# A change to a kernel

A Trainium2 kernel in raw Bass. Each change is traced through the code before it is run; then its result is given, and at the end why.

## The inputs

From the reference program:

~~~python
kernel_name = 'mk_sandwich_d1_jaxref_r8_4d51bd'
~~~

The reference program's inputs, by name, type and shape:

~~~text
L0_attn_x: float32 [4, 512, 128]
L0_attn_Wq: float32 [128, 128]
L0_attn_Wk: float32 [128, 128]
L0_attn_Wv: float32 [128, 128]
L0_attn_Wo: float32 [128, 128]
L0_ffn_w_ln1: float32 [128]
L0_ffn_Wq: float32 [128, 1024]
L0_ffn_Wkva: float32 [128, 48]
L0_ffn_Wkvb: float32 [16, 512]
L0_ffn_Wo: float32 [1024, 128]
L0_ffn_w_ln2: float32 [128]
L0_ffn_Wgate: float32 [128, 8]
L0_ffn_expert_bias: float32 [8]
L0_ffn_Wg: float32 [8, 128, 64]
L0_ffn_Wu: float32 [8, 128, 64]
L0_ffn_Wd: float32 [8, 64, 128]
L0_ffn_sWg: float32 [1, 128, 64]
L0_ffn_sWu: float32 [1, 128, 64]
L0_ffn_sWd: float32 [1, 64, 128]
~~~

## The kernel

This version passes the check below. Parts that the changes do not touch are left out, as marked.

~~~python
from contextlib import ExitStack
import concourse.bass as bass
from concourse import mybir
F32 = mybir.dt.float32
F32R = mybir.dt.float32r
BF16 = mybir.dt.bfloat16
ALU = mybir.AluOpType
ACT = mybir.ActivationFunctionType
AX = mybir.AxisListType
P = 128
B, T, C = 4, 512, 128
NT = T // P
H = 16
G, HG = 4, 4
D1 = C // H
# ... lines 16 to 18 left out
E, I = 8, 64
EPS = 1e-5
MROW = 96
TWO_ONES = 1.0 + 0x3F80 / 2.0 ** 23
# ... lines 23 to 33 left out
    hh, k = 2 * (c // 5) + (c % 5) // 2, (c % 5) % 2
# ... lines 35 to 37 left out
LAYER = [PHASES[n // G][0] for n in range(NG)]
# ... lines 39 to 42 left out
def beside():
    def prep1(b, at):
        names = ("ln1", "ln1n", "x1T", "q1", "k1", "parts1", "parts1b", "store1")
        return [(*slot, name, b, 0) for slot, name in zip((*at[:4], at[3], *at[5:], at[-1]), names)]
    def row(b, *stages):
        out = []
        for (n, h), name, part in stages:
            out.append((n, h, name, b, part))
            if name in ("o1y", "lnb", "route"):
                out.append((*divmod(HG * n + h + 1, HG), name + "2", b, part))
        return out
    def experts(b, n, tight):
        k = 4 * n
        order = [("o2T", 0), ("o2y", 0), ("rms2", 0), ("x3T", 0), ("logit", 0), ("route", 0), ("shared", 0), ("pairA", 0),
                 ("pairA", 1), ("combT", 0), ("pairB", 0), ("pairA", 2), ("pairB", 1), ("pairA", 3), ("pairB", 2),
                 ("pairB", 3), ("y3", 0), ("fin", 0)]
        slots = ((1, 2, 4, 5, 6, 7, 7, 8, 9, 10, 11, 11, 12, 12, 13, 14, 14, 15) if tight else
                 (1, 2, 4, 5, 6, 7, 7, 8, 9, 10, 11, 12, 12, 13, 14, 14, 15, 17))
# ... lines 61 to 70 stand in the diff
    plan += [(1 + g, 0, "load1", 1, g) for g in range(G)]
    plan += [(part // HG, part % HG, "clear2", 0, part) for part in range(G + 1)]
    plan += prep1(2, ((1, 1), (1, 2), (1, 3), (2, 1), (2, 2), (2, 3), (3, 1)))
    plan += row(2, ((4, 3), "v1", 0), ((8, 2), "v1c", 0))
    plan += [(5 + g, 0, "load1", 2, g) for g in range(G)]
    plan += row(0, ((5, 0), "o1T", 0), ((5, 1), "o1y", 0), ((6, 0), "lna", 0), ((6, 2), "lna2", 0), ((7, 0), "lnb", 0),
                ((7, 1), "x2T", 0), ((7, 2), "kst", 0), ((7, 2), "latv", 0), ((7, 3), "qabs", 0), ((7, 3), "kst2", 0),
                ((8, 0), "qabs", 1), ((8, 0), "ropeA", 0), ((8, 0), "ropeA", 1), ((8, 1), "ropeB", 0), ((8, 2), "ropeB", 1),
                ((8, 2), "ropeA", 2), ((8, 2), "ropeA", 3), ((8, 3), "ropeB", 2), ((9, 0), "ropeB", 3), ((9, 1), "load2", 0), ((9, 3), "load2", 1), ((10, 2), "load2", 2),
                ((11, 2), "load2", 3))
    plan += prep1(3, ((9, 1), (9, 2), (9, 3), (10, 0), (10, 1), (10, 3), (11, 0)))
    plan += row(3, ((10, 2), "v1", 0), ((12, 2), "v1c", 0))
    plan += [(12, g, "load1", 3, g) for g in range(G)]
    plan += row(1, ((9, 1), "o1T", 0), ((9, 3), "o1y", 0), ((10, 2), "lna", 0), ((11, 0), "lna2", 0), ((11, 2), "lnb", 0),
                ((12, 0), "x2T", 0), ((12, 1), "kst", 0), ((12, 1), "latv", 0), ((12, 2), "qabs", 0),
                ((12, 3), "qabs", 1), ((12, 3), "kst2", 0), ((13, 0), "ropeA", 0), ((13, 0), "ropeA", 1), ((13, 1), "ropeB", 0), ((13, 2), "ropeB", 1),
                ((13, 2), "ropeA", 2), ((13, 2), "ropeA", 3), ((13, 3), "ropeB", 2), ((14, 0), "ropeB", 3), ((16, 3), "load2", 0), ((17, 0), "load2", 1),
                ((17, 1), "load2", 2), ((17, 2), "load2", 3))
    plan += row(2, ((13, 0), "o1T", 0), ((13, 1), "o1y", 0), ((14, 0), "lna", 0), ((14, 2), "lna2", 0), ((15, 0), "lnb", 0),
                ((15, 2), "x2T", 0), ((15, 3), "qabs", 0), ((16, 0), "qabs", 1), ((16, 1), "kst", 0),
                ((16, 2), "latv", 0), ((16, 2), "kst2", 0), ((17, 0), "ropeA", 0), ((17, 0), "ropeA", 1), ((17, 1), "ropeB", 0), ((17, 2), "ropeB", 1),
                ((17, 2), "ropeA", 2), ((17, 2), "ropeA", 3), ((17, 3), "ropeB", 2), ((18, 0), "ropeB", 3), ((21, 0), "load2", 0), ((22, 0), "load2", 1),
                ((23, 0), "load2", 2), ((24, 0), "load2", 3))
    plan += row(0, ((20, 0), "experts_in", 0))
    plan += row(0, ((18, 1), "o2T", 0), ((18, 2), "o2y", 0), ((19, 0), "rms2", 0), ((20, 1), "x3T", 0), ((20, 2), "logit", 0),
# ... lines 96 to 98 left out
    plan += row(3, ((21, 0), "o1T", 0), ((21, 1), "o1y", 0), ((21, 3), "lna", 0), ((22, 1), "lna2", 0), ((22, 3), "lnb", 0),
                ((23, 0), "x2T", 0), ((23, 1), "qabs", 0), ((23, 2), "qabs", 1), ((23, 2), "ropeA", 0), ((23, 2), "ropeA", 1), ((23, 3), "ropeB", 0), ((24, 0), "ropeB", 1),
                ((24, 0), "ropeA", 2), ((24, 0), "ropeA", 3), ((24, 1), "ropeB", 2),
                ((24, 1), "kst", 0), ((24, 2), "latv", 0), ((24, 2), "kst2", 0), ((24, 3), "ropeB", 3), ((25, 0), "load2", 0), ((26, 0), "load2", 1),
                ((27, 0), "load2", 2), ((28, 0), "load2", 3))
    plan += experts(1, 25, False)
    two = experts(2, 29, True)
    plan += [e for e in two if e[2] not in ("y3", "fin")]
    plan += row(3, ((33, 1), "o2T", 0), ((33, 1), "o2y", 0)) + row(2, ((33, 1), "y3", 0))
    plan += row(3, ((33, 1), "rms2", 0), ((33, 1), "x3T", 0), ((33, 1), "logit", 0)) + row(2, ((33, 1), "fin", 0))
    plan += [(33, 2, name, 3, part) for name, part in (
# ... lines 110 to 112 left out
    return sorted(plan, key=lambda e: (e[0], e[1]))
BESIDE = beside()
LAST = max(e[0] for e in BESIDE)
TAKES = {"turnmax": (1, 0, 0, 0), "x1T": (1, 0, 0, 0), "q1": (2, 0, 1, 0), "k1": (0, 0, 1, 0), "v1": (1, 0, 0, 0), "wprod": (2, 0, 0, 0),
         "wturn": (1, 0, 0, 0), "ln1": (0, 1, 0, 0), "ln1n": (0, 0, 0, 1), "o1T": (1, 0, 0, 0), "o1y": (1, 0, 0, 0), "o1y2": (0, 1, 0, 0),
         "lna2": (0, 1, 0, 0), "lnb": (0, 0, 0, 1), "x2T": (1, 0, 0, 0), "kst": (2, 0, 1, 0),
         "latv": (1, 0, 0, 0), "qabs": (1, 0, 0, 0), "ropeA": (2, 0, 1, 0), "ropeA2": (0, 0, 1, 0), "o2T": (2, 0, 0, 0), "o2y": (1, 1, 0, 0),
# ... lines 120 to 123 left out
for _, _, _stage, _b, _part in BESIDE:
    BANK0[_stage, _b, _part], NORM0[_stage, _b], JOB0[_stage, _b, _part], TILE0[_stage, _b] = _n
    if _stage in ("x1T", "x2T", "x3T"):
# ... lines 127 to 130 left out
for _u in range(_n[0]):
    _k = _u - BANK0["o2T", B - 1, 0]
    BANK.append(4 if _u == BANK0["y3", B - 1, 0] else 6 + _u % 2 if _k < 0 else (6, 7, 0, 1, 2, 3)[_k % 6])
# ... lines 134 to 137 left out
for _, _, _stage, _b, _part in BESIDE:
# ... lines 139 to 142 left out
for _, _, _stage, _b, _part in BESIDE:
    if _stage in ("qabs", "ropeB"):
        QTILE[_stage, _b, _part] = len(QTILE)
SCALE_OF, TURN_ORDER, _k = {}, {}, 0
for _, _, _stage, _b, _ in BESIDE:
    if _stage in ("ln1", "o1y2", "lna2", "o2y", "y3"):
        _k += 1
        SCALE_OF[{"ln1": "ln1n", "o1y2": "lna", "lna2": "lnb", "o2y": "rms2", "y3": "fin"}[_stage], _b] = _k
        _k += _stage == "lna2"
    if _stage in ("ln1n", "lnb", "rms2"):
        TURN_ORDER[_stage, _b] = len(TURN_ORDER)
ONT_AFTER, _k = {}, 0
for _, _, _stage, _b, _ in BESIDE:
# ... lines 156 to 158 left out
def block_program(nc, x, wqkv, wo1, wkva, wq_nope, wq_rope, wkvb, wo2, ln1w, ln2w, wgate, gbias, wgu, wgu_s, wd,
                  wd_s, ident, masks, rope1, ropek, ropeq, rank, expert_rows, out):
    with ExitStack() as ctx:
        def sb(name, shape, dt=F32):
            return ctx.enter_context(nc.sbuf_tensor(name, shape, dt))
        def sem(name):
            return ctx.enter_context(nc.semaphore(name))
        wqkv_sb = sb("wqkv_sb", [P, 3, C])
# ... lines 167 to 178 left out
        maskb = sb("maskb", [P, 2, P], BF16)
        rope1_sb = sb("rope1_sb", [P, 2, T])
# ... lines 181 to 185 left out
        xs = [sb(f"x{b}", [P, NT, C]) for b in range(B)]
# ... lines 187 to 189 left out
        mv = [sb(f"mv{k}", [P, NT, 2]) for k in range(4)]
        ve = [sb(f"ve{k}", [P, NT]) for k in range(4)]
        rstd = [sb(f"rstd{k}", [P, NT]) for k in range(4)]
        nmean = [sb(f"nmean{k}", [P, NT]) if k != 2 else None for k in range(4)]
# ... lines 194 to 200 left out
        QS1 = sb("QS1", [P, H, T], BF16)
        KS1 = sb("KS1", [P, H, T], BF16)
        V1 = sb("V1", [P, NT, H, 32])
        QC = sb("QC", [P, 2, 2, T], F32R)
        QS2 = sb("QS2", [P, H, T], F32R)
# ... lines 206 to 208 left out
        NM = sb("NM", [P, NT, H])
# ... lines 210 to 213 left out
        PG = sb("PG", [P, 2, UNITS, T])
        OT = sb("OT", [P, T])
        rec = sb("rec", [P, NT, HG])
        ON1 = sb("ON1", [P, NT, H * D1])
# ... lines 218 to 222 left out
        masks_sb = PG[:, 0, 8, 0:2 * P].rearrange("p (a b) -> p a b", a=2)
        erow_sb = pa_flat[:, 8 * T:9 * T].rearrange("p (a b) -> p a b", a=4)
        wkvb_sb = pa_flat[:, 9 * T:9 * T + H * LAT].rearrange("p (g h r) -> p g h r", g=G, h=HG)
        wco_t = pa_flat[:, 9 * T + H * LAT:9 * T + 2 * H * LAT].rearrange("p (a b) -> p a b", a=2)
# ... lines 227 to 230 left out
        k_flat = KS1[:].rearrange("p a t -> p (a t)").bitcast(F32)
# ... lines 232 to 244 left out
        hres = [sb("hres0", [P, NT, C])[:], room1[:, 3 * T:4 * T].rearrange("p (t c) -> p t c", t=NT),
                room1[:, 2 * T:3 * T].rearrange("p (t c) -> p t c", t=NT),
                k_flat[:, T:2 * T].rearrange("p (t c) -> p t c", t=NT)]
        scr_1 = nc.dram_tensor("scr_1", [B, 5, 2, P, T], BF16, kind="Internal")
        scr_2 = nc.dram_tensor("scr_2", [B, 6, 2, P, T], F32, kind="Internal")
        ps = ctx.enter_context(nc.psum_tensor("ps", [P, 8, T], F32))
# ... lines 251 to 256 stand in the diff
        score_fill, fill_read = sem("score_fill"), sem("fill_read")
        rec_ready = sem("rec_ready")
        m_step, m_copied = sem("m_step"), sem("m_copied")
        m_stacked = [sem(f"m_stacked{g}") for g in range(G)]
        st_ready, exp_done = sem("st_ready"), sem("exp_done")
        causal = sem("causal")
        pv, ot_ready, o_turned, on_ready = sem("pv"), sem("ot_ready"), sem("o_turned"), sem("on_ready")
        bank_full = sem("bank_full")
        bank_read = [sem(f"bank_read{k}") for k in range(8)]
        y_normed, yc_normed, hres_ready, scale_ready = sem("y_normed"), sem("yc_normed"), sem("hres_ready"), sem("scale_ready")
        var_ready, xn_ready, x1_ready = sem("var_ready"), sem("xn_ready"), sem("x1_ready")
        xT1_ready, xT2_ready, xT3_ready = sem("xT1_ready"), sem("xT2_ready"), sem("xT3_ready")
        terms_ready, whole_ready = sem("terms_ready"), [sem("whole_ready0"), sem("whole_ready1")]
        job_done = [sem("job_done0"), sem("job_done1")]
        high1, middle1, rest1, low1 = ([sem(f"{name}{k}") for k in range(2)] for name in ("high1", "middle1", "rest1", "low1"))
        blocks_zero = sem("blocks_zero")
        stored1 = sem("stored1")
        stack1_in = [sem(f"stack1_in{g}") for g in range(G)]
        vc_ready, v1_ready, v2_ready = sem("vc_ready"), sem("v1_ready"), sem("v2_ready")
        k_high, k_low = sem("k_high"), sem("k_low")
        ont_ready, y_ready = sem("ont_ready"), sem("y_ready")
        q_high, q_low = sem("q_high"), sem("q_low")
        q_stored = [sem("q_stored0"), sem("q_stored1")]
        stack2_in = [sem(f"stack2_in{g}") for g in range(G)]
        gate_in, gate_exp, comb_ready, ct_high, ct_low = (sem("gate_in"), sem("gate_exp"), sem("comb_ready"),
                                                          sem("ct_high"), sem("ct_low"))
        tanh_ready, gated, h_ready = sem("tanh_ready"), sem("gated"), sem("h_ready")
# ... lines 284 to 291 stand in the diff
                 (wgate_sb[:], wgate[:]), (gbias_sb[:], gbias[:]), (rank_sb[:], rank[:]))
        BLOCK_LOADS = []
        for h in range(HG):
            rows, heads = slice(NOPE * h, NOPE * h + NOPE), slice(G * h, G * h + G)
# ... lines 296 to 302 stand in the diff
            return bank_read[BANK[u]], USE[u] + 1
        def joined(j):
            return whole_ready[j % 2], j // 2 + 1
        def stream(engine_main, stages):
            for n in range(-3, LAST + 1):
                for hh in range(HG):
                    if n >= -2:
                        engine_main(n, hh)
                    for m, h, stage, b, part in BESIDE:
                        if (m, h) == (n, hh) and stage in stages:
                            stages[stage](b, part)
        block = ctx.enter_context(nc.Block())
        @block.sync
        def _(sp):
            x_seq = x.rearrange("(b n p) c -> b p n c", b=B, p=P)
            out_seq = out.rearrange("(b n p) c -> b p n c", b=B, p=P)
# ... lines 319 to 326 stand in the diff
                g = m % G
                sp.wait_ge(m_copied, m + 1)
                if LAYER[m] == 1:
                    sp.dma_start(QS1[MROW:MROW + 3, HG * g:HG * g + HG, :],
                                 MP[:, m % 2, 0:T // 2].bitcast(BF16)).then_inc(m_stacked[g], 16)
# ... lines 332 to 341 stand in the diff
                        sp.wait_ge(ready[k], b + 1)
                    for copy in ((a, 3 + a) if a < 2 else (a,)):
                        sp.dma_start(scr_1[b, copy].rearrange("k p t -> p k t"), halves[:, a]).then_inc(stored1, 16)
# ... lines 345 to 351 stand in the diff
                heads = slice(HG * g, HG * g + HG)
                first = 10 * b * P + HG * g
                rows = [[2 * H * T, 3 * D1], [0, 3], [1, HG * T]]
                sp.dma_start(QS1[0:72, heads, :], bass.AP(scr_1, first * T, rows)).then_inc(stack1_in[g], 16)
                rows = [[2 * H * T, 3 * D1], [2 * P * T, 3], [1, HG * T]]
                sp.dma_start(KS1[0:72, heads, :], bass.AP(scr_1, (first + H) * T, rows)).then_inc(stack1_in[g], 16)
            def store2(stage):
                def _(b, part):
                    c = QTILE[stage, b, part]
                    sp.wait_ge(q_low, c + 1)
                    tile = part if stage == "qabs" else 2 + part
                    sp.dma_start(scr_2[b, tile].rearrange("a p t -> p a t"), QC[:, c % 2, :, :].bitcast(F32))\
                      .then_inc(q_stored[c % 2], 16)
                return _
            def load2(b, g):
                pair = 2 * (g // 2)
                tiles = [QTILE["qabs", b, 0], QTILE["qabs", b, 1], QTILE["ropeB", b, pair], QTILE["ropeB", b, pair + 1]]
                for k in range(2):
                    sp.wait_ge(q_stored[k], 16 * max([c // 2 + 1 for c in tiles if c % 2 == k] + [1]))
                if b == 0:
                    sp.wait_ge(cleared, LAYER2)
                else:
                    sp.wait_ge(st_ready, UNITS * (first_group(2, b - 1) + g + 1))
                heads = slice(HG * g, HG * g + HG)
                for a in range(2):
                    for t in range(2):
                        sp.dma_start(QS2[DK2 * a + 8 * t:DK2 * a + 8 * t + 8, heads, :].bitcast(F32),
                                     scr_2[b, t, a].rearrange("(r h) t -> r h t", h=H)[:, heads, :])\
                          .then_inc(stack2_in[g], 16)
                    for odd in range(2):
                        rows = scr_2[b, 2 + pair + odd, a, 64 * (g % 2):64 * (g % 2) + 64]
                        sp.dma_start(QS2[DK2 * a + LAT + odd:DK2 * a + DK2:2, heads, :].bitcast(F32),
                                     rows.rearrange("(h i) t -> i h t", h=HG)).then_inc(stack2_in[g], 16)
            def experts_in(b, _):
                sp.wait_ge(st_ready, UNITS * (first_group(1, B - 1) + G))
                for dst, src in LATE_LOADS:
                    sp.dma_start(dst, src).then_inc(loaded_late, 16)
# ... lines 389 to 395 stand in the diff
        def _(pe):
            def products(dst, n, h, i, k):
                if LAYER[n] == 1:
                    pe.matmul(dst, QS1[0:MROW, h, P * i:P * i + P], KS1[0:MROW, h, 0:P * k], start=True, stop=False)
                else:
                    pe.matmul(dst, QS2[0:MROW, h, P * i:P * i + P], K1[0:MROW, SEQ[n] % 2, 0:P * k], start=True,
                              stop=False)
                return pe.matmul(dst[:, P * (k - 1):P * k], identb[:], maskb[:, 0, :], start=False, stop=True)
# ... lines 404 to 416 left out
            def scores_t1(dst, h, j):
                q0 = P * j
                return pe.matmul(dst, KS1[:, h, q0:q0 + P], QS1[:, h, q0:T], start=True, stop=True)
# ... lines 420 to 469 left out
            def main(n, hh):
                if hh == 0 and n + 2 < NG:
                    m = n + 2
                    if m == 0:
                        pe.wait_ge(consts_ready, CONSTS)
# ... lines 475 to 492 left out
            def turnmax(n, _):
                pe.wait_ge(m_step, MSTEPS[n + 1])
                dst = bank(BANK0["turnmax", n, 0])
# ... lines 496 to 503 left out
            def turn_tile(stage):
                def _(b, part):
                    u = BANK0[stage, b, part]
                    if u == 0:
                        pe.wait_ge(loaded_first, ALL_FIRST)
                    pe.wait_ge(xn_ready, TURN_OF.index(u) + 1)
                    dst = bank(u)
                    for t in range(NT):
                        mm = pe.transpose(dst[:, P * t:P * t + P], xn[:, t, :], ident_sb[:])
                    mm.then_inc(bank_full, 1)
                return _
            def project(u, w, xT, rows=P):
# ... lines 516 to 522 stand in the diff
                    project(BANK0["q1", b, 0] + k, wuv_sb[:, k, :], xT1)
            def v1(b, _):
                dst = bank(BANK0["v1", b, 0])
                for t in range(NT):
                    mm = pe.matmul(dst[:, P * t:P * t + P], xT1[:, P * t:P * t + P], wqkv_sb[:, 2, :], start=True, stop=True)
                mm.then_inc(bank_full, 1)
            def wprod(b, _):
                u = BANK0["wprod", 0, 0]
                pe.wait_ge(loaded, ALL_LOADED)
                for k, w in enumerate((wqn_sb, wo2_sb)):
                    dst = bank(u + k)
                    for g in range(G):
                        mm = pe.matmul(dst[:, 0:H * LAT].rearrange("c (h g r) -> c g h r", h=HG, g=G)[:, g], w[:, g, :],
                                       wkvb_sb[:, g], start=True, stop=True)
                    mm.then_inc(bank_full, 1)
            def wturn(b, _):
                u = BANK0["wturn", 0, 0]
# ... lines 540 to 571 left out
            def qabs(b, part):
                pe.wait_ge(xT2_ready, b + 1)
                project(BANK0["qabs", b, part], wabs_sb[:, part, :], xT2[:])
# ... lines 575 to 631 left out
            stream(main, dict(
                y3part=y3part, turnmax=turnmax, x1T=turn_tile("x1T"), q1=q1, v1=v1, wprod=wprod, wturn=wturn, o1T=o1T,
                o1y=outputs("o1y", lambda b: ONT_AFTER["o1T", b], [wo1_sb[:]]), x2T=turn_tile("x2T"), kst=kst, latv=latv,
                qabs=qabs, ropeA=ropeA, o2T=o2T,
# ... lines 636 to 638 left out
        def _(act):
            act.wait_ge(blocks_zero, 1)
            for dst, src in BLOCK_LOADS:
                act.dma_start(dst, src).then_inc(loaded, 16)
            def main(n, hh):
                if 0 <= n < NG:
                    u = n * UNITS + 5 * (hh // 2) + 2 * (hh % 2)
                    scale = (D1 if LAYER[n] == 1 else D2) ** -0.5
                    if hh == 0 and n >= 2:
                        act.wait_ge(pv, n - 1)
                    if n <= 1 and hh == 0:
                        act.wait_ge(consts_ready, WCO if n else CONSTS)
                    for k in range(2 + hh % 2):
                        act.wait_ge(st_ready, u + k + 1)
                        act.activation(PG[:, n % 2, unit_place(LAYER[n], (u + k) % UNITS), :], ps[:, ST0 + (u + k) % 3, :],
                                       ACT.Exp, scale=scale).then_inc(exp_done, 1)
# ... lines 655 to 662 left out
            def turnmax(m, _):
                if m >= 2:
                    act.wait_ge(m_stacked[(m - 2) % G], 16 * ((m - 2) // G + 1))
                src = full(BANK0["turnmax", m, 0])
# ... lines 667 to 669 left out
                else:
                    act.activation(MP[0:2 * HG, m % 2, :], src[0:2 * HG, :], ACT.Copy).then_inc(m_copied, 1)
                act.wait_ge(m_copied, m + 1)
                act.sem_inc(bank_read[bank_of(BANK0["turnmax", m, 0])], 1)
            def take(stage, dst, ready, scale=1.0):
                def _(b, part):
                    src = full(BANK0[stage, b, part])
                    act.activation(dst, src, ACT.Copy, scale=scale).then_inc(ready, 1)
                    act.wait_ge(ready, b + 1)
                    act.sem_inc(bank_read[bank_of(BANK0[stage, b, part])], 1)
                return _
            def parts1(b, _):
# ... lines 682 to 687 left out
            def parts1b(b, _):
# ... lines 689 to 692 left out
            def v1(b, _):
                src = full(BANK0["v1", b, 0])
                if b:
                    act.wait_ge(v1_ready, b)
                act.activation(vc[:].rearrange("p t c -> p (t c)"), src, ACT.Copy).then_inc(vc_ready, 1)
                act.wait_ge(vc_ready, b + 1)
                act.sem_inc(bank_read[bank_of(BANK0["v1", b, 0])], 1)
            def turned(stage):
                def _(b, part):
                    for a in range(TAKES[stage][0]):
                        u = BANK0[stage, b, 0] + a
                        src = full(u)
                        act.activation(ONT[:, a, :], src, ACT.Copy).then_inc(ont_ready, 1)
                        act.wait_ge(ont_ready, ONT_AFTER[stage, b] - TAKES[stage][0] + a + 1)
                        act.sem_inc(bank_read[bank_of(u)], 1)
# ... lines 708 to 716 left out
            def latv(b, _):
                src = full(BANK0["latv", b, 0])
# ... lines 719 to 722 left out
                act.activation(V2[:, b % 2, :, 0:LAT], src[:, 0:NT * LAT].rearrange("p (t r) -> p t r", t=NT), ACT.Copy)\
                   .then_inc(v2_ready, 1)
                act.wait_ge(v2_ready, b + 1)
                act.sem_inc(bank_read[bank_of(BANK0["latv", b, 0])], 1)
# ... lines 727 to 729 left out
            def qabs(b, part):
                c = QTILE["qabs", b, part]
                src = full(BANK0["qabs", b, part])
                slot_sent(c)
                act.activation(QC[:, c % 2, 0, :], src, ACT.Copy).then_inc(q_high, 1)
            def ropeB(b, part):
                c, j = QTILE["ropeB", b, part], JOB0["ropeA", b, part]
# ... lines 737 to 742 left out
            def o1y(b, _):
                u = BANK0["o1y", b, 0]
                src = full(u)
                if b:
                    act.wait_ge(x1_ready, b)
                act.activation(y_b[:].rearrange("p t c -> p (t c)"), src, ACT.Copy).then_inc(y_ready, 1)
                act.wait_ge(y_ready, b + 1)
                act.sem_inc(bank_read[bank_of(u)], 1)
            def affine(dst, src, scales, adds):
                for t in range(NT):
                    last = act.activation(dst[:, t, :], src[:, t, :], ACT.Identity, scale=scales[:, t:t + 1],
# ... lines 754 to 759 left out
            def ln1n(b, _):
                if b == 0:
                    return
                act.wait_ge(scale_ready, SCALE_OF["ln1n", b])
                tile_free("ln1n", b)
                affine(xn, xs[b], rstd[0], nmean[0]).then_inc(xn_ready, 1)
            def lna(b, _):
                act.wait_ge(scale_ready, SCALE_OF["lna", b])
                affine(y_b, y_b, rstd[1], nmean[1]).then_inc(y_normed, 1)
            def lnb(b, _):
                act.wait_ge(scale_ready, SCALE_OF["lnb", b] + 1)
                tile_free("lnb", b)
                affine(xn, xs[b], rstd_xn, nmean_xn).then_inc(xn_ready, 1)
            def lnb2(b, _):
                if b == 2:
                    act.wait_ge(stored1, STORED1 * B)
                affine(hres[b], xs[b], rstd[1], nmean[1]).then_inc(hres_ready, 1)
            def rms2(b, _):
                act.wait_ge(scale_ready, SCALE_OF["rms2", b])
                tile_free("rms2", b)
                affine(xn, hres[b], rstd[2], None).then_inc(xn_ready, 1)
            def fin(b, _):
                act.wait_ge(scale_ready, SCALE_OF["fin", b])
                affine(y_c, y_c, rstd[3], nmean[3]).then_inc(yc_normed, 1)
            def combT(b, _):
                src = full(BANK0["combT", b, 0])
                act.activation(CT[0:E, :], src[0:E, :], ACT.Copy).then_inc(ct_high, 1)
            def tanh(stage):
                def _(b, part):
                    k = 5 * b + (0 if stage == "shared" else part + 1)
                    rows = I if stage == "shared" else P
                    src = full(BANK0[stage, b, part])
                    if k >= 2:
                        act.wait_ge(gated, k - 1)
                    act.activation(sg[0:rows, k % 2, :], src[0:rows, :], ACT.Tanh, scale=0.5).then_inc(tanh_ready, 1)
                return _
            stream(main, dict(
                turnmax=turnmax, x1T=take("x1T", xT1, xT1_ready), v1=v1, parts1=parts1, parts1b=parts1b,
                o1T=turned("o1T"), o1y=o1y, ln1n=ln1n, lna=lna, lnb=lnb, lnb2=lnb2, rms2=rms2, fin=fin,
                x2T=take("x2T", xT2[:], xT2_ready, ln1w_sb[:]), kst2=kst2, latv=latv, qabs=qabs, ropeB=ropeB,
                o2T=turned("o2T"), x3T=take("x3T", xT3, xT3_ready, ln2w_sb[:]), logit=logit, combT=combT,
                shared=tanh("shared"), pairA=tanh("pairA")))
        @block.gpsimd
        def _(pool):
            steps = [0]
            def step(ins):
                steps[0] += 1
# ... lines 807 to 812 stand in the diff
                    pool.wait_ge(var_ready, NORM0[stage, b] + 1)
                    power(chain)
                    if stage == "o2y":
                        pool.sem_inc(scale_ready, 1)
                    else:
# ... lines 818 to 823 stand in the diff
            def lna2(b, _):
                scale("lna2", 1)(b, 0)
                k = SCALE_OF["lnb", b]
                pool.wait_ge(scale_ready, k)
                step(pool.tensor_tensor(sq[:], mv[1][:, :, 1], rstd[1][:], ALU.mult))
                step(pool.tensor_tensor(sq[:], sq[:], rstd[1][:], ALU.mult))
                step(pool.tensor_scalar(sq[:], sq[:], EPS, None, ALU.add))
                step(pool.tensor_tensor(sq[:], sq[:], half[:], ALU.pow))
                if b:
                    pool.wait_ge(xn_ready, TURN_ORDER["lnb", b - 1] + 1)
                pool.tensor_tensor(rstd_xn[:], rstd[1][:], sq[:], ALU.mult)
                pool.tensor_tensor(nmean_xn[:], nmean[1][:], sq[:], ALU.mult).then_inc(scale_ready, 1)
            def fin(b, _):
                pool.wait_ge(yc_normed, b + 1)
                pool.tensor_tensor(xs[b][:], xs[b][:], y_c, ALU.add).then_inc(out_ready, 1)
# ... lines 839 to 841 left out
            def clear2(_, part):
                if part < G:
                    clear(pool.memset(QS2[64:P, HG * part:HG * part + HG].bitcast(F32), 0.0), V1_ONES + 1 + part)
                else:
# ... lines 846 to 850 left out
                    clear(pool.memset(K1[MROW:P].bitcast(F32), 1.0), n + 5)
            def join_terms(stage, ops):
                def _(b, part):
                    j = JOB0[stage, b, part]
                    if stage == "k1" and b == 0:
                        return
                    pool.wait_ge(terms_ready, j + 1)
                    pool.tensor_tensor(whole[:, j % 2, :], terms[:, j % 2, 0, :], terms[:, j % 2, 1, :], ops[part % 2])\
                        .then_inc(whole_ready[j % 2], 1)
                return _
            def parts1(b, _):
                for k, stage in enumerate(("q1", "k1")):
# ... lines 863 to 866 left out
                    pool.tensor_tensor(terms[:, j, 0, :], whole[:, j, :], halves[:, 0, k, :], ALU.subtract).then_inc(rest1[k], 1)
            def parts1b(b, _):
                for k, stage in enumerate(("q1", "k1")):
# ... lines 870 to 873 left out
                    pool.tensor_tensor(halves[:, 2, k, :], terms[:, j, 0, :], halves[:, 1, k, :], ALU.subtract).then_inc(low1[k], 1)
                    pool.wait_ge(low1[k], b + 1)
                    pool.sem_inc(job_done[j], 1)
            def v1c(b, _):
# ... lines 878 to 880 left out
                pool.tensor_copy(V1[:, :, :, 0:D1], vc[:].rearrange("p t (h d) -> p t h d", h=H)).then_inc(v1_ready, 1)
            def ropeB(b, part):
                c, j = QTILE["ropeB", b, part], JOB0["ropeA", b, part] % 2
# ... lines 884 to 886 left out
                pool.tensor_tensor(QC[:, c % 2, 1, :], whole[:, j, :], QC[:, c % 2, 0, :].bitcast(F32), ALU.subtract)\
                    .then_inc(q_low, 1)
                pool.wait_ge(q_low, c + 1)
                pool.sem_inc(job_done[j], 1)
# ... lines 891 to 905 left out
            def main(n, hh):
                if hh == 0 and 1 <= n <= NG and LAYER[n - 1] == 1:
                    causal_blocks1(n - 1)
                if hh == 2 and 0 <= n < NG and LAYER[n] == 2:
                    causal_blocks2(n)
            clear(pool.memset(half[:], -0.5), HALF)
# ... lines 912 to 918 stand in the diff
        @block.vector
        def _(dve):
            steps = [0]
            def step(ins):
                steps[0] += 1
                ins.then_inc(dve_step, 1)
                dve.wait_ge(dve_step, steps[0])
            def moments(src, chain):
                for t in range(NT):
                    last = dve.bn_stats(stats[:, t, :], src[:, t, :])
                step(last)
                for t in range(NT):
# ... lines 931 to 938 stand in the diff
            def reduce_fill(n, k, src, dst):
                dve.wait_ge(score_fill, n * FILLS + k + 1)
                dve.tensor_reduce(dst, src, AX.X, ALU.max, negate=True).then_inc(fill_read, 1)
            def maximum(n, hh, i):
                h = HG * (n % G) + hh
                k = 2 * hh + hh // 2 + i
                bank = ps[:, (n * FILLS + k) % 2, :]
                src, dst = ((bank, NM[:, 3, h:h + 1]), (bank[:, 0:3 * P], NM[:, 2, h:h + 1]),
                            (bank.rearrange("p (a k) -> p a k", a=2), NM[:, 1, h - 1:h + 1]),
                            (bank.rearrange("p (a k) -> p a k", a=4), NM[:, 0, h - hh:h + 1]))[i]
                reduce_fill(n, k, src, dst)
            def split_max(n, i):
                m = NM[:, :, HG * (n % G):HG * (n % G) + HG]
                if i == 0:
                    dve.wait_ge(fill_read, (n + 1) * FILLS)
                    if n:
                        dve.wait_ge(bank_full, BANK0["turnmax", n - 1, 0] + 1)
                elif MSTEPS[n] + i < MSTEPS[n + 1]:
                    dve.wait_ge(m_step, MSTEPS[n] + i)
                if LAYER[n] == 1:
                    if i == 0:
                        dve.tensor_copy(MB[:, :, 0, :], m).then_inc(m_step, 1)
                    elif i == 1:
                        dve.tensor_tensor(MRest[:], m, MB[:, :, 0, :], ALU.subtract).then_inc(m_step, 1)
                    elif i == 2:
                        dve.tensor_copy(MB[:, :, 1, :], MRest[:]).then_inc(m_step, 1)
                    else:
                        dve.tensor_tensor(MB[:, :, 2, :], MRest[:], MB[:, :, 1, :], ALU.subtract).then_inc(m_step, 1)
                elif i == 0:
                    dve.tensor_copy(MF[:, :, 0, :], m).then_inc(m_step, 1)
                elif i == 1:
                    dve.tensor_tensor(MF[:, :, 1, :], m, MF[:, :, 0, :].bitcast(F32), ALU.subtract).then_inc(m_step, 1)
            def divide(n, i):
                w, on = (D1, ON1) if LAYER[n] == 1 else (LAT, ON2)
# ... lines 973 to 981 left out
                if n == first_group(2, 0):
                    dve.wait_ge(stored1, STORED1 * B)
                dve.tensor_tensor(on[:].rearrange("p t (h d) -> p t h d", h=H)[:, :, HG * (n % G):HG * (n % G) + HG, :],
                                  bank[:, :, :, 0:w], rec[:].unsqueeze(3).to_broadcast([P, NT, HG, w]), ALU.mult)\
# ... lines 986 to 995 left out
            def ln1(b, _):
                if b == 0:
                    dve.wait_ge(x0_loaded, 16)
                else:
                    dve.wait_ge(x_loaded, 16 * (B - 1))
                moments(xs[b], 0)
                layer_var(0)
# ... lines 1003 to 1015 stand in the diff
                    if j >= 2:
                        dve.wait_ge(job_done[j % 2], j // 2)
                    for k in range(2):
                        src = full(u + k)
                        last = dve.tensor_tensor(terms[:, j % 2, k, :], src, table[:, k, :], ALU.mult)
                        last.then_inc(bank_read[bank_of(u + k)], 1)
                    dve.wait_ge(*was_read(u + 1))
                    dve.sem_inc(terms_ready, 1)
                return _
            def rotation_of_pair(u, j, second, table):
                if j >= 2:
                    dve.wait_ge(job_done[j % 2], j // 2)
                for k in range(2):
                    bank = u + (1 - k if second else k)
                    last = dve.tensor_tensor(terms[:, j % 2, k, :], full(bank), table[:, k, :], ALU.mult)
                    if second:
                        last.then_inc(bank_read[bank_of(bank)], 1)
                if second:
                    dve.wait_ge(*was_read(u))
                    dve.sem_inc(terms_ready, 1)
                else:
# ... lines 1037 to 1043 stand in the diff
                rotation_of_pair(BANK0["q1", b, 0], j, True, rope1_sb)
                if b == 0:
                    dve.tensor_tensor(whole[:, j % 2, :], terms[:, j % 2, 0, :], terms[:, j % 2, 1, :], ALU.subtract)\
                       .then_inc(whole_ready[j % 2], 1)
            def parts1(b, _):
                if b == 0:
                    j = JOB0["k1", 0, 0] % 2
                    dve.wait_ge(high1[1], 1)
                    dve.tensor_tensor(terms[:, j, 0, :], whole[:, j, :], halves[:, 0, 1, :], ALU.subtract).then_inc(rest1[1], 1)
            def parts1b(b, _):
                if b == 0:
                    j = JOB0["k1", 0, 0] % 2
                    dve.wait_ge(middle1[1], 1)
                    dve.tensor_tensor(halves[:, 2, 1, :], terms[:, j, 0, :], halves[:, 1, 1, :], ALU.subtract).then_inc(low1[1], 1)
                    dve.wait_ge(low1[1], 1)
                    dve.sem_inc(job_done[j], 1)
            def ln1n(b, _):
                if b == 0:
                    dve.wait_ge(scale_ready, SCALE_OF["ln1n", 0])
                    for t in range(NT):
                        last = dve.tensor_scalar(xn[:, t, :], xs[0][:, t, :], rstd[0][:, t:t + 1], nmean[0][:, t:t + 1],
                                                 ALU.mult, ALU.add)
# ... lines 1066 to 1068 left out
            def wprod(b, _):
                dve.wait_ge(loaded, ALL_LOADED)
                dve.tensor_copy(erow[:], erow_sb).then_inc(consts_ready, 1)
                u = BANK0["wprod", 0, 0]
                dve.tensor_copy(wabs_sb[:].rearrange("p a b -> p (a b)").rearrange("p (r h) -> p r h", h=H),
                                full(u)[:, 0:H * LAT].rearrange("p (h r) -> p r h", h=H)).then_inc(bank_read[bank_of(u)], 1)
                dve.tensor_copy(wco_t.rearrange("p a b -> p (a b)"), full(u + 1)[:, 0:H * LAT])\
                   .then_inc(bank_read[bank_of(u + 1)], 1)
            def wturn(b, _):
                u = BANK0["wturn", 0, 0]
                dve.tensor_copy(wco_sb[:].rearrange("p a b -> p (a b)"), full(u)[:, 0:2 * P]).then_inc(bank_read[bank_of(u)], 1)
                dve.wait_ge(*was_read(u))
                dve.sem_inc(consts_ready, 1)
# ... lines 1082 to 1087 left out
            def lna2(b, _):
                dve.wait_ge(x1_ready, b + 1)
                moments(xs[b], 1)
                layer_var(1)
            def kst2(b, _):
                j = JOB0["kst", b, 0]
                dve.wait_ge(k_high, b + 1)
                dve.tensor_tensor(K2[0:2 * DK2, b % 2, :], whole[0:2 * DK2, j % 2, :],
                                  K1[0:2 * DK2, b % 2, :].bitcast(F32), ALU.subtract).then_inc(k_low, 1)
                dve.wait_ge(k_low, b + 1)
                dve.sem_inc(job_done[j % 2], 1)
            def qabs(b, part):
                u, c = BANK0["qabs", b, part], QTILE["qabs", b, part]
# ... lines 1101 to 1103 left out
                dve.tensor_tensor(QC[:, c % 2, 1, :], full(u), QC[:, c % 2, 0, :].bitcast(F32), ALU.subtract)\
                   .then_inc(q_low, 1)
                dve.wait_ge(q_low, c + 1)
                dve.sem_inc(bank_read[bank_of(u)], 1)
            def o2y(b, _):
                u = BANK0["o2y", b, 0]
                dve.wait_ge(hres_ready, b + 1)
                dve.tensor_tensor(hres[b], hres[b], full(u).rearrange("p (t c) -> p t c", t=NT), ALU.add)\
# ... lines 1112 to 1114 left out
                step(dve.tensor_tensor(sums[:], mv[2][:, :, 0], mv[2][:, :, 0], ALU.mult))
                dve.scalar_tensor_tensor(out=ve[2][:], in0=sums[:], scalar=EPS, in1=mv[2][:, :, 1], op0=ALU.add,
                                         op1=ALU.add).then_inc(var_ready, 1)
            def wide(v):
                return v.unsqueeze(2).to_broadcast([P, NT, E])
            def logit(b, _):
                u = BANK0["logit", b, 0]
                dve.tensor_tensor(lg, full(u)[:, 0:NT * E].rearrange("p (t e) -> p t e", t=NT),
                                  gbias_sb[:].unsqueeze(1).to_broadcast([P, NT, E]), ALU.add).then_inc(bank_read[bank_of(u)], 1)
                dve.wait_ge(*was_read(u))
                step(dve.tensor_reduce(mx, lg, AX.X, ALU.max))
                dve.tensor_tensor(key, lg, wide(mx), ALU.subtract).then_inc(gate_in, 1)
            def choose(prob, chosen):
                step(dve.tensor_reduce(mx, prob, AX.X, ALU.max))
                step(dve.tensor_tensor(eq, prob, wide(mx), ALU.is_ge))
                step(dve.tensor_tensor(key, eq, rank_sb[:], ALU.mult))
# ... lines 1131 to 1136 left out
            def route2(b, _):
# ... lines 1138 to 1142 left out
                dve.tensor_tensor(comb, s2, wide(sums[:]), ALU.mult).then_inc(comb_ready, 1)
            def combT(b, _):
# ... lines 1145 to 1149 left out
                dve.sem_inc(bank_read[bank_of(u)], 1)
            def gate(stage):
                def _(b, part):
                    u = BANK0[stage, b, part]
                    k = 5 * b + (0 if stage == "shared" else part + 1)
                    rows, row = (I, 4) if stage == "shared" else (P, part)
# ... lines 1156 to 1158 left out
                    dve.scalar_tensor_tensor(out=gs[0:rows, :], in0=sg[0:rows, k % 2, :], scalar=1.0,
                                             in1=full(u)[0:rows, :], op0=ALU.add, op1=ALU.mult).then_inc(gated, 1)
                    dve.wait_ge(gated, k + 1)
                    dve.sem_inc(bank_read[bank_of(u)], 1)
# ... lines 1163 to 1165 left out
                    if stage == "shared":
                        dve.wait_ge(*was_read(u + 1))
                        dve.sem_inc(h_ready, 1)
                return _
            def pairB(b, part):
# ... lines 1171 to 1173 left out
                dve.tensor_tensor(HH[:, part, :], HH[:, part, :], full(u), ALU.mult).then_inc(h_ready, 1)
                dve.wait_ge(h_ready, 5 * b + part + 2)
                dve.sem_inc(bank_read[bank_of(u)], 1)
# ... lines 1177 to 1186 left out
            dve.memset(KS1[64:P].bitcast(F32), 0.0).then_inc(consts_ready, 1)
            stream(main, dict(
                ln1=ln1, ln1n=ln1n, parts1=parts1, parts1b=parts1b, consts=consts, q1=q1, k1=k1, wprod=wprod, wturn=wturn,
# ... lines 1190 to 1192 left out
def _constants(np):
# ... lines 1194 to 1203 left out
    rope1 = np.stack([cos1[d % half1], np.where(d < half1, -1, 1)[:, None].astype(np.float32) * sin1[d % half1]], axis=1)
    rope1 = np.repeat(rope1, H, axis=0)
# ... lines 1206 to 1217 left out
    return dict(ident=ident, masks=masks, rope1=rope1, ropek=ropek, ropeq=ropeq, rank=rank, expert_rows=rows)
def _layouts(np, w):
# ... lines 1220 to 1223 left out
    wqkv = np.stack([wq[plain1].T, wq[turned1].T, wk[plain1].T, wk[turned1].T, a["L0_attn_Wv"].T], axis=1)
# ... lines 1225 to 1253 left out
~~~

## The check

Each version is built for the chip and then run in the instruction-level simulator with its race detector on. The run must end, and the outputs must be finite and agree with the reference within bounds. A version can fail by a data race, a semaphore race, a deadlock, NaN or inf, wrong values, a read of memory that it has not written, or a refusal by the build. The simulator fills memory that was never written with NaN and refuses most reads of bytes that still belong to an earlier tile.

## Change 1, to the kernel above

~~~diff
--- before.py
+++ after.py
@@ -61,10 +61,11 @@
         return row(b, *((divmod(k + s, HG), name, part) for s, (name, part) in zip(slots, order)))
     plan = [(n - 1, 1, "turnmax", n, 0) for n in range(NG)]
     pre = -3
-    plan += [(pre, 0, name, 0, 0) for name in ("ln1", "ln1n", "consts", "x1T", "q1", "k1", "parts1", "parts1b", "v1",
-                                                 "v1c", "store1")]
+    plan += [(pre, 0, name, b, 0) for name, b in (
+        ("ln1", 0), ("ln1n", 0), ("consts", 0), ("x1T", 0), ("q1", 0), ("k1", 0), ("ln1", 1), ("parts1", 0), ("ln1s", 1),
+        ("parts1b", 0), ("v1", 0), ("v1c", 0), ("store1", 0))]
     plan += [(pre, 0, "load1", 0, g) for g in range(G)]
-    plan += row(1, ((pre, 0), "ln1", 0), ((pre, 0), "ln1n", 0)) + row(0, ((pre, 0), "wprod", 0), ((pre, 0), "wturn", 0))
+    plan += row(1, ((pre, 0), "ln1n", 0)) + row(0, ((pre, 0), "wprod", 0), ((pre, 0), "wturn", 0))
     plan += [(pre, 0, name, 1, 0) for name in ("x1T", "q1", "k1")]
     plan += row(1, ((-2, 0), "v1", 0), ((-2, 0), "parts1", 0), ((-2, 2), "parts1b", 0), ((-2, 3), "store1", 0),
                 ((4, 2), "v1c", 0))
@@ -251,6 +252,7 @@
         ST0, BK_O = 2, 5
         loaded_first, loaded_qkv, loaded, x_loaded = sem("loaded_first"), sem("loaded_qkv"), sem("loaded"), sem("x_loaded")
         x0_loaded, wuv_ready = sem("x0_loaded"), sem("wuv_ready")
+        loaded_rope, ones_ready = sem("loaded_rope"), sem("ones_ready")
         loaded_late = sem("loaded_late")
         consts_ready, cleared = sem("consts_ready"), sem("cleared")
         dve_step, pool_step = sem("dve_step"), sem("pool_step")
@@ -284,8 +286,7 @@
         out_ready, out_sent = sem("out_ready"), sem("out_sent")
         odd_rows = ropeq.rearrange("(r two) k t -> r two k t", two=2)[:, 1]
         FIRST_LOADS = ((ident_sb[:], ident[:]), (masks_sb, masks[:]))
-        QKV_LOADS = [(wqkv_sb[:], wqkv[:, 0:5:2])]
-        QKV_LOADS += [(rope1_sb[2 * H * d + H * s:2 * H * d + H * s + H], rope1[H * d:H * d + H]) for d in range(D1 // 2) for s in range(2)]
+        ROPE_LOADS = [(rope1_sb[2 * H * d + H * s:2 * H * d + H * s + H], rope1[H * d:H * d + H]) for d in range(D1 // 2) for s in range(2)]
         LOADS = ((erow_sb, expert_rows[:]),
                  (wo1_sb[:], wo1[:]), (ln1w_sb[:], ln1w[:]), (wkva_sb[:], wkva[:]), (wqr_sb[:], wq_rope[:, 0]),
                  (ropek_sb[:], ropek[:]), (ropeq_sb[0:P // 2], odd_rows), (ropeq_sb[P // 2:P], odd_rows), (ln2w_sb[:], ln2w[:]),
@@ -296,7 +297,7 @@
             BLOCK_LOADS += [(wqn_sb[rows], wq_nope[:, heads]), (wo2_sb[rows], wo2[:, heads]), (wkvb_sb[rows, :, h, :], wkvb[:, heads])]
         LATE_LOADS = ((wgu_sb, wgu[:]), (wgus_sb, wgu_s[:]), (wd_sb, wd[:]), (wds_sb, wd_s[:]))
         STORED1 = 16 * 5
-        ALL_FIRST, ALL_QKV, ALL_LOADED = 16 * len(FIRST_LOADS), 16 * len(QKV_LOADS), 16 * (len(LOADS) + len(BLOCK_LOADS))
+        ALL_FIRST, ALL_LOADED = 16 * len(FIRST_LOADS), 16 * (len(LOADS) + len(BLOCK_LOADS))
         STACK_ZEROS, CONSTS, EROW, WCO = 1, 2, 3, 4
         HALF, QUERY_ZEROS, V1_ONES, LAYER2 = 1, 2, 3, 3 + G + 5
         def was_read(u):
@@ -319,8 +320,11 @@
             sp.dma_start(xs[0][:], x_seq[0]).then_inc(x0_loaded, 16)
             for dst, src in FIRST_LOADS:
                 sp.dma_start(dst, src).then_inc(loaded_first, 16)
-            for dst, src in QKV_LOADS:
-                sp.dma_start(dst, src).then_inc(loaded_qkv, 16)
+            sp.dma_start(wqkv_sb[:], wqkv[:, 0:5:2]).then_inc(loaded_qkv, 16)
+            for dst, src in ROPE_LOADS:
+                sp.dma_start(dst, src).then_inc(loaded_rope, 16)
+            for k in range(1, B):
+                sp.dma_start(xs[k][:], x_seq[k]).then_inc(x_loaded, 16)
             for dst, src in LOADS:
                 sp.dma_start(dst, src).then_inc(loaded, 16)
             def turnmax(m, _):
@@ -332,10 +336,6 @@
                 else:
                     sp.dma_start(QS2[MROW:MROW + 2, HG * g:HG * g + HG, :].bitcast(F32),
                                  MP[0:2 * HG, m % 2, :]).then_inc(m_stacked[g], 16)
-            def ln1(b, _):
-                if b == 0:
-                    for k in range(1, B):
-                        sp.dma_start(xs[k][:], x_seq[k]).then_inc(x_loaded, 16)
             def store1(b, _):
                 for a, ready in enumerate((high1, middle1, low1)):
                     for k in range(2):
@@ -345,7 +345,7 @@
             def load1(b, g):
                 sp.wait_ge(stored1, STORED1 * (b + 1))
                 if b == 0:
-                    sp.wait_ge(consts_ready, CONSTS)
+                    sp.wait_ge(ones_ready, 1)
                     sp.wait_ge(cleared, QUERY_ZEROS)
                 else:
                     sp.wait_ge(st_ready, UNITS * (first_group(1, b - 1) + g + 1))
@@ -389,7 +389,7 @@
             def fin(b, _):
                 sp.wait_ge(out_ready, b + 1)
                 sp.dma_start(out_seq[b], xs[b][:]).then_inc(out_sent, 16)
-            stream(lambda n, hh: None, dict(turnmax=turnmax, ln1=ln1, store1=store1, load1=load1, qabs=store2("qabs"), ropeB=store2("ropeB"),
+            stream(lambda n, hh: None, dict(turnmax=turnmax, store1=store1, load1=load1, qabs=store2("qabs"), ropeB=store2("ropeB"),
                               load2=load2, experts_in=experts_in, fin=fin))
             sp.wait_ge(out_sent, 16 * B)
         @block.tensor
@@ -516,7 +516,7 @@
                 pe.matmul(bank(u)[0:rows, :], w, xT, start=True, stop=True).then_inc(bank_full, 1)
             def q1(b, _):
                 if b == 0:
-                    pe.wait_ge(loaded_qkv, ALL_QKV)
+                    pe.wait_ge(loaded_qkv, 16)
                     pe.wait_ge(wuv_ready, 2)
                 pe.wait_ge(xT1_ready, b + 1)
                 for k in range(2):
@@ -807,6 +807,9 @@
                 ins.then_inc(pool_step, 1)
                 pool.wait_ge(pool_step, steps[0])
             def power(chain):
+                if chain != 2:
+                    pool.tensor_scalar(nmean[chain][:], mv[chain][:, :, 0], -1.0, None, ALU.mult)
+                    step(pool.tensor_scalar(ve[chain][:], mv[chain][:, :, 1], EPS, None, ALU.add))
                 step(pool.tensor_tensor(rstd[chain][:], ve[chain][:], half[:], ALU.pow))
             def scale(stage, chain):
                 def _(b, part):
@@ -818,6 +821,16 @@
                         pool.tensor_tensor(nmean[chain][:], nmean[chain][:], rstd[chain][:], ALU.mult)\
                             .then_inc(scale_ready, 1)
                 return _
+            def consts(b, _):
+                pool.wait_ge(scale_ready, SCALE_OF["ln1n", 0])
+                pool.wait_ge(consts_ready, STACK_ZEROS)
+                pool.memset(KS1[MROW:P].bitcast(F32), TWO_ONES).then_inc(ones_ready, 1)
+                pool.wait_ge(ones_ready, 1)
+            def ln1(b, _):
+                if b != 1:
+                    scale("ln1", 0)(b, 0)
+            def ln1s(b, _):
+                scale("ln1", 0)(b, 0)
             def lna(b, _):
                 pool.wait_ge(y_normed, b + 1)
                 pool.tensor_tensor(xs[b][:], xs[b][:], y_b[:], ALU.add).then_inc(x1_ready, 1)
@@ -912,7 +925,7 @@
             clear(pool.memset(QS1[64:P].bitcast(F32), 0.0), QUERY_ZEROS)
             clear(pool.memset(V1[:], 1.0), V1_ONES)
             stream(main, dict(
-                clear2=clear2, ln1=scale("ln1", 0), q1=join_terms("q1", [ALU.add]), k1=join_terms("k1", [ALU.subtract]), parts1=parts1, parts1b=parts1b, v1c=v1c,
+                clear2=clear2, consts=consts, ln1=ln1, ln1s=ln1s, q1=join_terms("q1", [ALU.add]), k1=join_terms("k1", [ALU.subtract]), parts1=parts1, parts1b=parts1b, v1c=v1c,
                 o1y2=scale("o1y2", 1), lna=lna, lna2=lna2, kst=join_terms("kst", [ALU.add]),
                 ropeA=join_terms("ropeA", [ALU.subtract, ALU.add]), ropeB=ropeB,
                 o2y=scale("o2y", 2), y3=scale("y3", 3), fin=fin))
@@ -931,8 +944,7 @@
                     last = dve.bn_aggr(mv[chain][:, t, :], stats[:, t, :])
                 step(last)
             def layer_var(chain):
-                dve.tensor_scalar(nmean[chain][:], mv[chain][:, :, 0], -1.0, None, ALU.mult)
-                dve.tensor_scalar(ve[chain][:], mv[chain][:, :, 1], EPS, None, ALU.add).then_inc(var_ready, 1)
+                dve.sem_inc(var_ready, 1)
             def full(u):
                 dve.wait_ge(bank_full, u + 1)
                 return ps[:, bank_of(u), :]
@@ -1003,13 +1015,11 @@
             def consts(b, _):
                 dve.wait_ge(loaded_first, ALL_FIRST)
                 dve.tensor_copy(identb[:], ident_sb[:])
-                dve.tensor_copy(maskb[:], masks_sb)
-                dve.wait_ge(loaded_qkv, ALL_QKV)
+                dve.tensor_copy(maskb[:], masks_sb).then_inc(consts_ready, 1)
+                dve.wait_ge(loaded_qkv, 16)
                 for k in range(2):
                     dve.tensor_copy(wuv_sb[:, k, :].rearrange("c (d s h) -> c d s h", d=D1 // 2, s=2),
                                     wqkv_sb[:, 0:2, P // 2 * k:P // 2 * k + P // 2].rearrange("c s (d h) -> c d s h", h=H))                       .then_inc(wuv_ready, 1)
-                dve.wait_ge(consts_ready, STACK_ZEROS)
-                dve.memset(KS1[MROW:P].bitcast(F32), TWO_ONES).then_inc(consts_ready, 1)
             def rotation(stage, table):
                 def _(b, part):
                     u, j = BANK0[stage, b, part], JOB0[stage, b, part]
@@ -1037,7 +1047,7 @@
                     last.then_inc(terms_ready, 1)
             def q1(b, _):
                 if b == 0:
-                    dve.wait_ge(loaded_qkv, ALL_QKV)
+                    dve.wait_ge(loaded_rope, 16 * len(ROPE_LOADS))
                 rotation_of_pair(BANK0["q1", b, 0], JOB0["q1", b, 0], False, rope1_sb)
             def k1(b, _):
                 j = JOB0["k1", b, 0]
~~~

### Trace

1. Hunks in order.
 - Plan: `ln1` for b=1 moves ahead of `parts1` for b=0, and a new stage name `ln1s` (b=1) follows `parts1`.
 - Semaphores: `loaded_rope` and `ones_ready` are added.
 - Load lists: `QKV_LOADS` splits into one wqkv DMA and `ROPE_LOADS`; `ALL_QKV` is removed.
 - SP: the `xs[1..3]` loads move to the front and the `ln1` stage goes. `load1` for b=0 waits `ones_ready` in place of `consts_ready`.
 - PE `q1` waits `loaded_qkv` 16.
 - Pool `power`: computes `nmean` and `ve` from `mv` for chains 0, 1, 3. Pool `consts`, `ln1`, `ln1s` are added.
 - DVE `layer_var` becomes a bare `sem_inc(var_ready)`.
 - DVE `consts`: the `maskb` copy now increments `consts_ready`; the `KS1[MROW:P]` memset leaves DVE.
 - DVE `q1` waits `loaded_rope`.

2. Plan and numbering. The sort is stable, so slot (-3,0) holds: ln1 0, ln1n 0, consts, x1T 0, q1 0, k1 0, ln1 1, parts1 0, ln1s 1, parts1b 0, v1, v1c, store1, load1 x4, ln1n 1, wprod, wturn, x1T 1, q1 1, k1 1. SCALE_OF counts "ln1": b=0 gives 1 and b=1 gives 2, as before. TURN_ORDER stays 0 and 1. Bank, job and tile order among the printed consuming stages is unchanged. The line that looks `ln1s` up in TAKES is left out; stages such as `parts1` and `store1` pass through the same loop, and no printed line gives `ln1s` a bank, job or norm.

3. Load counts. D1 = 128/16 = 8, so ROPE_LOADS has 4*2 = 8 DMAs, and DVE waits 128, the full total. The single wqkv DMA gives 16, awaited in full by PE `q1` and DVE `consts`. PE `v1` reads `wqkv_sb[:, 2, :]` later on the same queue. DVE `k1` reads `rope1_sb` after DVE `q1`. `x_loaded` receives 3*16 = 48, and DVE `ln1` waits `16 * (B - 1)` = 48. Each `xs[b]` is its own buffer, and the early DMAs have no earlier user. Closed.

4. `consts_ready`. The KS1[64:P] memset raises 1, the maskb copy 2, erow 3, wturn 4. All come from DVE. Can Pool's `wait_ge(consts_ready, STACK_ZEROS)` be met by the maskb increment instead? The Trainium skill on PSUM says the VectorE queue is strict FIFO, and the increments are attached to engine instructions of that queue, the memset being the earlier. So 1 is the memset. PE and ACT waiting for 2 want `identb`, `maskb`, and `masks_sb` free for reuse in PG: the identb copy goes first, and the maskb copy carries the increment. The wuv copies that once preceded value 2 have their own `wuv_ready`, which PE awaits for 2. Closed.

5. Who orders the TWO_ONES memset now? It writes KS1 partitions 96..127 from Pool. The zero memset of 64..127 is an overlapping earlier write; Pool waits for its increment. Afterwards `ones_ready` = 1. SP waits `ones_ready` before the four `load1` of b=0, whose `KS1[0:72]` write overlaps the zero memset at 64..71; that order runs DVE, consts_ready, Pool, ones_ready, SP. `scores_t1` reads all 128 partitions of KS1. The PE wait that precedes it is left out; operands in rows 0..71 come only from load1, so a wait on stack1_in carries the ones as well. The QUERY_ZEROS wait for QS1 is still present.

6. `layer_var` as a bare increment. Could it fire before `mv` has landed? `moments` ends with `step(last)` on the final bn_aggr: `ins.then_inc(dve_step, 1)` followed by `dve.wait_ge(dve_step, steps[0])`. The earlier three aggregates precede it in the FIFO. The increment therefore follows complete data. Could it overtake the engine-attached `then_inc(var_ready, 1)` of `o2y`? Any later `layer_var` has two stepped waits in its `moments`, after that instruction. Closed by the `dve_step` waits.

7. New Pool operations. `tensor_scalar(nmean[0], mv[0][:, :, 0], -1.0, None, mult)` reads SBUF and writes SBUF; Pool `lna2` already uses `tensor_scalar` and the `mv[1][:, :, 1]` view. `nmean[2]` is None, but `chain != 2` guards it. Read after write: `ve` is stepped before `pow`; `nmean` is issued before the stepped `ve`, so each core has finished it when `ve` completes, and its reader uses the same partitions. `rstd` is stepped before the multiply. Closed.

8. `mv` is now read on Pool: can DVE overwrite it too early?
 - Chain 0, b=0 to 1: DVE `ln1n(0)` waits scale_ready 1, which Pool raises after both reads, and `ln1(1)` follows on DVE.
 - b=1 to 2: Pool raises scale_ready 2, ACT `ln1n(1)` waits it, then xn_ready, PE x1T, ACT xT1_ready, PE q1, bank_full, DVE `q1(1)`. `ln1(2)` sits at (1,1), after that. b=3 at (9,1) follows q1(2) likewise.
 - Chain 1: DVE `lna2` waits `x1_ready`, raised by Pool `lna`, later in the Pool stream than the o1y2 reads. From lna2(0) at (6,2) to o1y2(1) at (10,0): lnb, x2T and DVE kst2(0), which waits k_high, lie between.
 - Chain 3: the body of `y3` on DVE is left out. New `y_c` contents can only be made after Pool `fin(b)` has read the old ones, and `fin(b)` follows `y3(b)` on Pool.

9. `nmean`/`ve` write against readers. ln1s(1) on Pool overwrites `nmean[0]` and `rstd[0]`, read by DVE `ln1n(0)`. Pool waits var_ready 2, raised after the stepped moments of ln1(1), behind ln1n(0). For chain 1, `lnb2(b)` on ACT reads `nmean[1]`; the old DVE write came just before var_ready, the new Pool write comes just after that same increment, so DVE's ordering is inherited.

10. Deadlock. Pool: ln1 0 needs only DVE ln1(0). `consts` waits scale_ready 1, raised by Pool itself, and consts_ready 1, from the memset before DVE's stream. q1 0 needs terms from DVE. ln1 1 returns at once through `if b != 1`. parts1 0 follows, with its body partly left out. ln1s(1) waits var_ready 2 from DVE `ln1(1)`, which stands before DVE `parts1(0)` and behind k1(0). DVE k1(0) needs only PE banks and job 1, with no `job_done` wait since j < 2; its `ln1(1)` needs x_loaded, issued unconditionally. Pool's detour holds parts1b(0) only until that finishes. DVE `parts1(0)` waits high1[1], whose source, `whole` from DVE k1(0), is already queued. No cycle. ACT ln1n(1) waits scale_ready 2 and comes after v1(0).

11. Weighing. The riskiest new access is Pool reading `mv[chain]` behind a bare `sem_inc`; the forward side closes at `step(last)` and the reverse side at scale_ready or x1_ready. The moved KS1 memset closes through `ones_ready` and `stack1_in`. Values are the same arithmetic on another engine. The remaining risk lies in left-out bodies (`y3`, `o1y2`, the TAKES lookup). The forecast is that the version passes.

Verdict before the run: it passes the check (chance of passing: 89 in 100).

### Result

The version passed the check. It also gave the right result on a Trainium2 chip.

## Why change 1 passed

A near version failed with a data race:

~~~text
RaceCondition: Serialization hazard (Pool instruction with Q7 core 6 writing SBUF partitions 96-111 then Pool instruction with Q7 core 0 writing SBUF partitions 96-111): the earlier instruction is Pool instruction #12 and engine Pool is only synchronized with Pool instructions through #11 when the current instruction issues; two Q7 cores both reading, or both writing, the same 16 SBUF partitions at the same time can corrupt data and hang the Pool engine (seen on trn2 hardware). Make the Pool engine wait for the earlier instruction's completion before it issues the current one.
Earlier instruction:
[cut]
~~~

From that version to this one:

~~~diff
--- before.py
+++ after.py
@@ -823,4 +823,5 @@
                 return _
             def consts(b, _):
+                pool.wait_ge(scale_ready, SCALE_OF["ln1n", 0])
                 pool.wait_ge(consts_ready, STACK_ZEROS)
                 pool.memset(KS1[MROW:P].bitcast(F32), TWO_ONES).then_inc(ones_ready, 1)
@@ -1015,5 +1016,5 @@
                 dve.wait_ge(loaded_first, ALL_FIRST)
                 dve.tensor_copy(identb[:], ident_sb[:])
-                dve.tensor_copy(maskb[:], masks_sb)
+                dve.tensor_copy(maskb[:], masks_sb).then_inc(consts_ready, 1)
                 dve.wait_ge(loaded_qkv, 16)
                 for k in range(2):
~~~

The easiest place to break is the moved memset, `pool.memset(KS1[MROW:P].bitcast(F32), TWO_ONES)`. The Q7 cores are counted from the operand's start partition. This memset starts at MROW = 96, so core 0 writes partitions 96-111. Pool instructions over all 128 partitions give 96-111 to core 6.

The Pool instruction just before it in the stream is `scale("ln1", 0)(0, 0)`'s last multiply into `nmean[0]`. It increments `scale_ready` but has no `step` wait. `pool.wait_ge(scale_ready, SCALE_OF["ln1n", 0])`, a wait for 1, holds the memset until that multiply is complete. The wait after the memset, `pool.wait_ge(ones_ready, 1)`, guards the next full-width Pool instruction in the same way.

The near version lacked the first wait. Its message names core 6 then core 0 on 96-111, with Pool synchronized only through #11. Instruction #12 is likely that multiply, since the `pow` before it is stepped; the message does not name the pair. The rule comes from the message and the settled core map; the differing line confirms it.

The near version also lacked `maskb`'s increment. `consts_ready` would then reach at most 3, below `WCO` = 4, so ACT's wait at n = 1 could never be met. That is a separate fault, not run to that point.

The trace in hindsight. The forecast was right, but the trace never tested the risk that the near version met. Steps 5 and 10 looked at the moved memset and its waits only for data order and deadlock. Step 10's "`consts` waits scale_ready 1, raised by Pool itself" quotes the saving line without its purpose: completing the earlier multiply before core numbering shifts at partition 96. Step 11 is false in "The riskiest new access is Pool reading `mv[chain]`": the riskiest is the `KS1[MROW:P]` write, closed by that wait. The recounts hold: 8 rope DMAs for 128, 48 for `x_loaded`, `consts_ready` 1 to 4. Steps 2, 5, 8 and 10 rested partly on left-out lines (TAKES, PE's wait, `y3`, `parts1`). The pass settles those doubts for the checker, and the correct chip run agrees.

To carry over. When a memset or other compute instruction that starts at a partition other than 0 moves to Pool, check that Pool waits for the completion of the preceding Pool instruction with another start partition, and again before the following one, even where their buffers differ.
